# A change to a kernel

A Trainium2 kernel in Tile for eight cores. Each change is traced through the code before it is run; then its result is given, and at the end why.

## The inputs

From the reference program:

~~~python
kernel_name = 'mk_xattn_ffn_d1_seqx_r8_f20e63'
~~~

The reference program's inputs, by name, type and shape, before any split over the cores:

~~~text
x: bfloat16 [16, 128, 256]
fside_S2_0: bfloat16 [128]
ctx_2048: bfloat16 [16, 128, 256]
L0_xattn_k: bfloat16 [16, 256]
L0_ffn_w_gate: bfloat16 [256, 8]
L0_ffn_w1: bfloat16 [8, 256, 512]
L0_ffn_w3: bfloat16 [8, 256, 512]
L0_ffn_w2: bfloat16 [8, 512, 256]
~~~

## The kernel

This version passes the check below.

~~~python
import numpy as np
import ml_dtypes
from concourse import mybir
import concourse.bass as bass
from concourse.libnrt import PhysicalAddress, logical_to_physical_core_id
from concourse.kernels.custom_comms.operand import get_peer_info
F32 = mybir.dt.float32
BF = mybir.dt.bfloat16
ALU = mybir.AluOpType
AF = mybir.ActivationFunctionType
CORES = ("core_a", "core_b", "hbm")
EPS = 1e-5
C = 64
def input_shard_spec():
    return {
        "x": (None, CORES, None),
        "ctx_2048": (None, CORES, None),
        "fside_S2_0": (CORES,),
        "L0_xattn_k": (CORES, None),
    }
def phys_of(arm, q):
    lg = arm.logical - arm.logical % 8 + q
    return PhysicalAddress.from_phys(logical_to_physical_core_id(lg, arm.node_id_4), node_id=arm.node_id_4)
def const_table():
    t = np.zeros((128, 128 * 4 + 64 + 8), np.float32)
    p = np.arange(128)[:, None]
    m = np.arange(128)[None, :]
    t[:, 0:128] = p == m
    t[:, 128:256] = p + m == 127
    t[:, 256:384] = (p % 16) == (m % 16)
    t[:, 384:512] = p <= m
    t[:, 512:576] = np.arange(1, 65)[None, :]
    t[:, 576:584] = -2e-7 * np.arange(8)[None, :]
    return t.astype(ml_dtypes.bfloat16)
def kernel(tc, ins, outs):
    nc = tc.nc
    x, ctx, kk, bias = ins["x"], ins["ctx_2048"], ins["L0_xattn_k"], ins["fside_S2_0"]
    wg, w1, w3, w2 = ins["L0_ffn_w_gate"], ins["L0_ffn_w1"], ins["L0_ffn_w3"], ins["L0_ffn_w2"]
    out = outs[0]
    V = nc.vector
    ctab = nc.inline_tensor(const_table())
    zero = nc.inline_tensor(np.zeros((2, 128), ml_dtypes.bfloat16))
    with (
        tc.sbuf_pool(name="const", bufs=1) as cp,
        tc.sbuf_pool(name="work", bufs=2) as wp,
        tc.tile_pool(name="dr", bufs=1, space=bass.MemoryType.DRAM) as dp,
        tc.psum_pool(name="pbig", bufs=4) as pbig,
        tc.psum_pool(name="pt", bufs=2) as pt,
        tc.psum_pool(name="pacc", bufs=1) as pacc,
    ):
        pad = dp.tile([2, 384], BF, name="pad")
        nc.gpsimd.dma_start(out=pad[:, 0:128], in_=zero[:, :])
        nc.sync.dma_start(out=pad[:, 128:384], in_=kk[:, :])
        warm = cp.tile([128, 512], BF, name="warm")
        V.memset(warm[:].bitcast(mybir.dt.uint32), 0)
        epsb = cp.tile([128, 1], F32, name="epsb")
        V.memset(epsb[:], EPS)
        ones = cp.tile([128, 128], BF, name="ones")
        V.memset(ones[:], 1.0 / 256)
        rcv = [cp.tile([128, 8, 256], BF, name="rcv%d" % h) for h in range(2)]
        V.memset(rcv[0][:].bitcast(mybir.dt.uint32), 0)
        nc.gpsimd.memset(rcv[1][:].bitcast(mybir.dt.uint32), 0)
        with tc.collective(replica_groups=[list(range(8))], shared_outs=[rcv[0][:], rcv[1][:]], sems=2) as cc, tc.manual_schedule():
            body(tc, nc, cp, wp, dp, pbig, pt, pacc, rcv, cc, ctab, pad, warm, epsb, ones,
                 x, ctx, bias, wg, w1, w3, w2, out)
def body(tc, nc, cp, wp, dp, pbig, pt, pacc, rcv, cc, ctab, pad, warm, epsb, ones, x, ctx, bias, wg, w1, w3, w2, out):
    V, S, T, G, D = nc.vector, nc.scalar, nc.tensor, nc.gpsimd, nc.sync
    xs = [cp.tile([128, 256], BF, name="xs%d" % h) for h in range(2)]
    cs = [cp.tile([128, 256], BF, name="cs%d" % h) for h in range(2)]
    gt = [cp.tile([128, 256], BF, name="gt%d" % h) for h in range(2)]
    gn = [cp.tile([128, 256], BF, name="gn%d" % h) for h in range(2)]
    ct = cp.tile([128, 584], BF, name="ct")
    sk = cp.tile([128, 2], BF, name="sk")
    wgs = cp.tile([128, 2, 8], BF, name="wgs")
    w1s = [cp.tile([128, 2, 2, 512], BF, name="w1s%d" % q) for q in range(4)]
    w3s = [cp.tile([128, 2, 2, 512], BF, name="w3s%d" % q) for q in range(4)]
    w2s = [cp.tile([128, 2, 4, 256], BF, name="w2s%d" % q) for q in range(4)]
    def rows(t, h):
        return t[:, h * 8:(h + 1) * 8, :].rearrange("b i l -> i b l")
    def load_w(q):
        D.dma_start(out=w1s[q][:], in_=w1[2 * q:2 * q + 2].rearrange("e (k p) i -> p e k i", p=128))
        D.dma_start(out=w3s[q][:], in_=w3[2 * q:2 * q + 2].rearrange("e (k p) i -> p e k i", p=128))
        D.dma_start(out=w2s[q][:], in_=w2[2 * q:2 * q + 2].rearrange("e (k p) i -> p e k i", p=128))
    G.dma_start(out=ct[:, 256:584], in_=ctab[:, 256:584])
    S.dma_start(out=xs[0][:], in_=rows(x, 0))
    D.dma_start(out=ct[:, 0:256], in_=ctab[:, 0:256])
    S.dma_start(out=xs[1][:], in_=rows(x, 1))
    D.dma_start(out=cs[0][:], in_=rows(ctx, 0))
    S.dma_start(out=cs[1][:], in_=rows(ctx, 1))
    for h in range(2):
        G.dma_start(out=sk[:, h:h + 1], in_=bias[h * 8:h * 8 + 8].unsqueeze(1).unsqueeze(2).to_broadcast([8, 16, 1]))
    G.dma_start(out=wgs[:], in_=wg[:, :].rearrange("(k p) e -> p k e", p=128))
    for h in range(2):
        p0 = pad[:]
        D.dma_start(out=gt[h][:], in_=bass.AP(p0.tensor, p0.offset + h * 384 + 1, [[1, 128], [1, 256]]))
    for q in range(4):
        load_w(q)
    S.preload_act_table_set("natural_log_exp_and_others")
    ident = ct[:, 0:128]
    flipm = ct[:, 128:256]
    bmask = ct[:, 256:384]
    tri = ct[:, 384:512]
    iota1 = ct[:, 512:576]
    tie = ct[:, 576:584]
    skf = cp.tile([128, 2], F32, name="skf")
    mh = [cp.tile([128, 128], BF, name="mh%d" % h) for h in range(2)]
    acc = [pacc.tile([128, 512], F32, name="acc%d" % h) for h in range(2)]
    res = [cp.tile([128, 256], F32, name="res%d" % h) for h in range(2)]
    xn = [cp.tile([128, 256], BF, name="xn%d" % h) for h in range(2)]
    P = [[cp.tile([128, 2, C], BF, name="P%d%d" % (h, q)) for q in range(4)] for h in range(2)]
    PTs = [cp.tile([128, 4, 128], BF, name="PTs%d" % h) for h in range(2)]
    wgh = cp.tile([128, 2, 2, 8], BF, name="wgh")
    z = [dict(), dict()]
    def warmup(n):
        wt = pt.tile([128, 512], F32, name="wt", tag="t")
        for i in range(n):
            T.matmul(wt[:], warm[:, 0:128], warm[:], start=True, stop=True)
    def ln_stats(h):
        st = wp.tile([128, 6], F32, name="st")
        mv = wp.tile([128, 2], F32, name="mv")
        rs = wp.tile([128, 1], F32, name="rs")
        V.bn_stats(st[:], xs[h][:])
        V.bn_aggr(mv[:], st[:])
        S.activation(rs[:], mv[:, 1:2], AF.Ln, bias=epsb[:])
        S.activation(rs[:], rs[:], AF.Exp, scale=-0.5)
        z[h].update(mv=mv, rs=rs)
    def ln_apply(h):
        v = cp.tile([128, 256], BF, name="v%d" % h)
        V.tensor_scalar(out=v[:], in0=xs[h][:], scalar1=z[h]["mv"][:, 0:1], scalar2=z[h]["rs"][:, 0:1], op0=ALU.subtract, op1=ALU.mult)
        z[h]["v"] = v
    def trans(h, src, name, evac):
        tp = pt.tile([128, 2, 128], BF, name="tp", tag="t")
        for s in range(2):
            T.transpose(tp[:, s, :], src[:, s * 128:(s + 1) * 128], ident)
        o = cp.tile([128, 2, 128], BF, name="%s%d" % (name, h))
        evac(o[:], tp[:])
        z[h][name] = o
    def toeplitz(h, evac):
        gp = pt.tile([128, 256], F32, name="gp", tag="t")
        T.matmul(gp[:], flipm, gt[h][:], start=True, stop=True)
        evac(gn[h][:], gp[:])
    def gate_prep():
        gm = pt.tile([128, 8], F32, name="gm", tag="t")
        for s in range(2):
            T.matmul(gm[:], ones[:], wgs[:, s, :], start=s == 0, stop=s == 1)
        wf = wp.tile([128, 2, 8], F32, name="wf")
        V.tensor_tensor(out=wf[:], in0=wgs[:], in1=gm[:].unsqueeze(1).to_broadcast([128, 2, 8]), op=ALU.subtract)
        V.tensor_scalar(out=wf[:], in0=wf[:], scalar1=1.0 / 30.0, scalar2=None, op0=ALU.mult)
        G.tensor_copy(wgh[:, 0], wf[:])
        G.tensor_tensor(out=wgh[:, 1], in0=wf[:], in1=wgh[:, 0], op=ALU.subtract)
    def kvm(h, s):
        kv = cp.tile([128, 8, 8, 16], BF, name="kv%d%d" % (h, s))
        V.tensor_tensor(
            out=kv[:],
            in0=z[h]["vT"][:, s, :].rearrange("p (i b) -> p i b", i=8).unsqueeze(2).to_broadcast([128, 8, 8, 16]),
            in1=z[h]["cT"][:, s, :].rearrange("p (j b) -> p j b", j=8).unsqueeze(1).to_broadcast([128, 8, 8, 16]),
            op=ALU.mult)
        z[h]["kv%d" % s] = kv
    def vxm(h):
        vx = wp.tile([128, 256], BF, name="vx")
        V.tensor_tensor(out=vx[:], in0=z[h]["v"][:], in1=cs[h][:], op=ALU.mult)
        z[h]["vx"] = vx
    def upm(h):
        up = pt.tile([128, 256], F32, name="up", tag="t")
        T.matmul(up[:], mh[h][:], z[h]["vx"][:], start=True, stop=True)
        z[h]["up"] = up
    def pum(h):
        pu = wp.tile([128, 256], BF, name="pu")
        V.tensor_tensor(out=pu[:], in0=z[h]["up"][:], in1=cs[h][:], op=ALU.mult)
        z[h]["pu"] = pu
    def resid(h):
        T.matmul(acc[h][:, 0:256], ident, xs[h][:], start=True, stop=False)
    def skipsum(h):
        T.matmul(acc[h][:, 0:256], ident, z[h]["pu"][:], start=False, stop=False)
    def conv(h, s, c):
        y = pbig.tile([128, 4, 8, 16], F32, name="y", tag="big")
        def sl(t):
            return z[h]["kv%d" % t][:, 4 * c:4 * c + 4].rearrange("p i j b -> p (i j b)")
        yo = y[:].rearrange("p i j b -> p (i j b)")
        if s == 0:
            T.matmul(yo, gn[h][:, 0:128], sl(0), start=True, stop=True)
        else:
            T.matmul(yo, gn[h][:, 128:256], sl(0), start=True, stop=False)
            T.matmul(yo, gn[h][:, 0:128], sl(1), start=False, stop=True)
        z[h]["y%d%d" % (s, c)] = y
    def prod(h, s, c, direct):
        y = z[h]["y%d%d" % (s, c)]
        pr = wp.tile([128, 4, 8, 16], BF, name="pr", bufs=4)
        src = y
        if not direct:
            src = wp.tile([128, 4, 8, 16], BF, name="yb")
            S.copy(src[:], y[:])
        V.tensor_tensor(
            out=pr[:], in0=src[:],
            in1=z[h]["cT"][:, s, c * 64:(c + 1) * 64].rearrange("p (i b) -> p i b", i=4).unsqueeze(2).to_broadcast([128, 4, 8, 16]),
            op=ALU.mult)
        z[h]["pr%d%d" % (s, c)] = pr
    def isum(h, s, c, last=False):
        pr = z[h]["pr%d%d" % (s, c)]
        for i in range(4):
            T.matmul(acc[h][:, s * 128:(s + 1) * 128], pr[:, i].rearrange("p j b -> p (j b)"), ident, start=False, stop=last and i == 3)
    def r_stats(h):
        sb = wp.tile([128, 256], BF, name="sb")
        S.copy(sb[:], acc[h][:, 0:256])
        st = wp.tile([128, 6], F32, name="st2")
        mv = wp.tile([128, 2], F32, name="mv2")
        V.bn_stats(st[:], acc[h][:, 0:256])
        V.bn_aggr(mv[:], st[:])
        z[h].update(sb=sb, mv2=mv)
    def r_trans(h):
        trans(h, z[h]["sb"], "sT", S.copy)
    def r_rstd(h):
        mv = z[h]["mv2"]
        ve = wp.tile([128, 1], F32, name="ve")
        nv = wp.tile([128, 1], F32, name="nv")
        y = wp.tile([128, 1], F32, name="yr")
        a = wp.tile([128, 1], F32, name="ar")
        I32 = mybir.dt.int32
        V.tensor_scalar(out=ve[:], in0=mv[:, 1:2], scalar1=EPS, scalar2=None, op0=ALU.add)
        V.tensor_scalar(out=nv[:], in0=mv[:, 1:2], scalar1=EPS, scalar2=-0.5, op0=ALU.add, op1=ALU.mult)
        V.tensor_scalar(out=y[:].bitcast(I32), in0=ve[:].bitcast(I32), scalar1=-0.5, scalar2=float(0x5F3759DF), op0=ALU.mult, op1=ALU.add)
        for _ in range(2):
            V.scalar_tensor_tensor(out=a[:], in0=y[:], scalar=nv[:, 0:1], in1=y[:], op0=ALU.mult, op1=ALU.mult)
            V.scalar_tensor_tensor(out=y[:], in0=a[:], scalar=1.5, in1=y[:], op0=ALU.add, op1=ALU.mult)
        z[h]["rs2"] = y
    def r_logits(h):
        lg = pt.tile([128, 8], F32, name="lg", tag="t")
        for s in range(2):
            for u in range(2):
                T.matmul(lg[:], z[h]["sT"][:, s, :], wgh[:, u, s, :], start=s == 0 and u == 0, stop=s == 1 and u == 1)
        t = wp.tile([128, 8], F32, name="t")
        S.activation(t[:], lg[:], AF.Tanh, scale=z[h]["rs2"][:, 0:1])
        z[h]["t"] = t
    def r_xn(h):
        V.tensor_scalar(out=xn[h][:], in0=acc[h][:, 0:256], scalar1=z[h]["mv2"][:, 0:1], scalar2=z[h]["rs2"][:, 0:1], op0=ALU.subtract, op1=ALU.mult)
    def r_top(h):
        nr = wp.tile([128, 8], F32, name="nr")
        V.tensor_tensor(out=nr[:], in0=z[h]["t"][:], in1=tie, op=ALU.add)
        m8 = wp.tile([128, 8], F32, name="m8")
        V.max(m8[:], nr[:])
        mask = wp.tile([128, 8], BF, name="mask")
        V.tensor_scalar(out=mask[:], in0=nr[:], scalar1=m8[:, 1:2], scalar2=None, op0=ALU.is_ge)
        r_xn(h)
        cum = pt.tile([128, 8], F32, name="cum", tag="t")
        T.matmul(cum[:], tri, mask[:], start=True, stop=True)
        key = wp.tile([128, 8], BF, name="key")
        V.tensor_tensor(out=key[:], in0=cum[:], in1=mask[:], op=ALU.mult)
        z[h].update(nr=nr, m8=m8, key=key)
    def r_P(h, q):
        V.tensor_tensor(
            out=P[h][q][:],
            in0=iota1.unsqueeze(1).to_broadcast([128, 2, C]),
            in1=z[h]["key"][:, 2 * q:2 * q + 2].unsqueeze(2).to_broadcast([128, 2, C]),
            op=ALU.is_equal)
    def r_w(h):
        nr, m8 = z[h]["nr"], z[h]["m8"]
        d = wp.tile([128, 8], F32, name="d")
        V.tensor_scalar(out=d[:], in0=nr[:], scalar1=m8[:, 0:1], scalar2=None, op0=ALU.subtract)
        th = wp.tile([128, 8], F32, name="th")
        S.activation(th[:], d[:], AF.Tanh, scale=15.0)
        den = wp.tile([128, 8], F32, name="den")
        V.tensor_scalar(out=den[:], in0=th[:], scalar1=-1.0, scalar2=1.0, op0=ALU.mult, op1=ALU.add)
        V.reciprocal(den[:], den[:])
        ed = wp.tile([128, 8], F32, name="ed")
        ssum = wp.tile([128, 1], F32, name="ssum")
        V.scalar_tensor_tensor(out=ed[:], in0=th[:], scalar=1.0, in1=den[:], op0=ALU.add, op1=ALU.mult, accum_out=ssum[:])
        V.reciprocal(ssum[:], ssum[:])
        w = wp.tile([128, 8], BF, name="w")
        V.tensor_scalar(out=w[:], in0=ed[:], scalar1=ssum[:, 0:1], scalar2=None, op0=ALU.mult)
        PW = [wp.tile([128, 2, C], BF, name="PW%d" % q) for q in range(4)]
        for q in range(4):
            G.tensor_tensor(out=PW[q][:], in0=P[h][q][:], in1=w[:, 2 * q:2 * q + 2].unsqueeze(2).to_broadcast([128, 2, C]), op=ALU.mult)
        z[h]["PW"] = PW
    def r_PT(h):
        ptp = pt.tile([128, 4, 128], BF, name="ptp", tag="t")
        for q in range(4):
            T.transpose(ptp[:, q, :], z[h]["PW"][q][:].rearrange("p e c -> p (e c)"), ident)
        S.copy(PTs[h][:], ptp[:])
    U = [(0, 0), (1, 0), (2, 0), (0, 1), (1, 1), (3, 0), (2, 1), (3, 1)]
    f = {}
    def gather(k):
        if k >= len(U):
            return
        q, h = U[k]
        xgp = pt.tile([128, 2, 128], F32, name="xgp", tag="t")
        for s in range(2):
            T.matmul(xgp[:, s, :], xn[h][:, s * 128:(s + 1) * 128], P[h][q][:].rearrange("p e c -> p (e c)"), start=True, stop=True)
        xg = wp.tile([128, 2, 128], BF, name="xg", bufs=3)
        S.copy(xg[:], xgp[:])
        f[k, "xg"] = xg
    def hid(k):
        if k >= len(U):
            return
        q, h = U[k]
        xg = f[k, "xg"]
        h1 = pbig.tile([128, 2, 4, C], F32, name="h1", tag="big")
        h3 = pbig.tile([128, 2, 4, C], F32, name="h3", tag="big")
        for hp, ws in ((h1, w1s[q]), (h3, w3s[q])):
            for e in range(2):
                for ib in range(4):
                    for s in range(2):
                        T.matmul(hp[:, e, ib, :], ws[:, e, s, ib * 128:(ib + 1) * 128], xg[:, s, e * C:(e + 1) * C], start=s == 0, stop=s == 1)
        sg = wp.tile([128, 2, 4, C], BF, name="sg")
        S.activation(sg[:], h1[:], AF.Silu)
        hh = wp.tile([128, 2, 4, C], BF, name="hh")
        V.tensor_tensor(out=hh[:], in0=h3[:], in1=sg[:], op=ALU.mult)
        f[k, "hh"] = hh
    def down(k):
        q, h = U[k]
        hh = f[k, "hh"]
        yp = pt.tile([128, 256], F32, name="yp", tag="t")
        for ib in range(4):
            for e in range(2):
                T.matmul(yp[e * C:(e + 1) * C, :], hh[:, e, ib, :], w2s[q][:, e, ib, :], start=ib == 0, stop=ib == 3)
        ys = wp.tile([128, 256], BF, name="ys")
        V.tensor_copy(ys[:], yp[:])
        f[k, "ys"] = ys
    def scatter(k):
        if k < 0:
            return
        q, h = U[k]
        n = [u[1] for u in U[:k]].count(h)
        T.matmul(acc[h][:, 256:512], PTs[h][:, q, :], f[k, "ys"][:], start=n == 0, stop=n == 3)
        if n == 3:
            V.tensor_tensor(out=rcv[h][:, 0, :], in0=acc[h][:, 256:512], in1=res[h][:], op=ALU.add)
            send(h)
    def send(h):
        for arm in tc.SwitchCoreId(engines=[mybir.EngineType.Pool]):
            r = arm.logical % 8
            if r != 0:
                info = get_peer_info(arm.pa, phys_of(arm, 0))
                cc.remote_dma(rcv[h][:, r, :], rcv[h][:, 0, :], remote_sem=cc.sems[h], pid=info.peer_pid,
                              routing_id=info.peer_routing_id, dma_engine_mask=info.peer_dma_mask)
            else:
                cc.wait_entry_barrier(synchronizes=[])
                tot = sum(bin(get_peer_info(phys_of(arm, q), arm.pa).peer_dma_mask).count("1") for q in range(1, 8))
                cc.wait_inc(cc.sems[h], tot, acquire=[rcv[h][:]])
        D.dma_start(
            out=out[:, :, :].rearrange("b (c h j) l -> h j b c l", c=8, h=2, j=8)[h],
            in_=rcv[h][:])
    warmup(7)
    ln_stats(0)
    ln_apply(0)
    trans(0, cs[0], "cT", S.copy)
    ln_stats(1)
    trans(0, z[0]["v"], "vT", V.tensor_copy)
    S.preload_act_table_set("silu_and_others")
    trans(1, cs[1], "cT", S.copy)
    kvm(0, 0)
    ln_apply(1)
    toeplitz(0, S.copy)
    kvm(0, 1)
    G.tensor_copy(skf[:], sk[:])
    for h in range(2):
        G.tensor_scalar(out=mh[h][:], in0=bmask, scalar1=skf[:, h:h + 1], scalar2=None, op0=ALU.mult)
    vxm(0)
    conv(0, 0, 0)
    conv(0, 0, 1)
    upm(0)
    conv(0, 1, 0)
    conv(0, 1, 1)
    prod(0, 0, 0, True)
    toeplitz(1, S.copy)
    resid(0)
    prod(0, 0, 1, False)
    pum(0)
    isum(0, 0, 0)
    prod(0, 1, 0, False)
    isum(0, 0, 1)
    skipsum(0)
    prod(0, 1, 1, False)
    isum(0, 1, 0)
    trans(1, z[1]["v"], "vT", S.copy)
    isum(0, 1, 1, True)
    kvm(1, 0)
    r_stats(0)
    r_trans(0)
    conv(1, 0, 0)
    conv(1, 0, 1)
    r_rstd(0)
    gate_prep()
    r_logits(0)
    kvm(1, 1)
    r_top(0)
    r_P(0, 0)
    gather(0)
    for q in range(1, 4):
        r_P(0, q)
    prod(1, 0, 0, False)
    prod(1, 0, 1, False)
    S.copy(res[0][:], acc[0][:, 0:256])
    vxm(1)
    upm(1)
    hid(0)
    conv(1, 1, 0)
    conv(1, 1, 1)
    resid(1)
    isum(1, 0, 0)
    isum(1, 0, 1)
    pum(1)
    r_w(0)
    gather(1)
    prod(1, 1, 0, False)
    prod(1, 1, 1, False)
    skipsum(1)
    isum(1, 1, 0)
    isum(1, 1, 1, True)
    hid(1)
    r_stats(1)
    r_PT(0)
    r_trans(1)
    down(0)
    r_rstd(1)
    gather(2)
    r_logits(1)
    S.copy(res[1][:], acc[1][:, 0:256])
    hid(2)
    r_top(1)
    for q in range(4):
        r_P(1, q)
    down(1)
    scatter(0)
    gather(3)
    r_w(1)
    hid(3)
    gather(4)
    down(2)
    scatter(1)
    r_PT(1)
    for k in range(3, 8):
        hid(k + 1)
        gather(k + 2)
        down(k)
        scatter(k - 1)
    scatter(7)
~~~

## The check

Each version is built for the chip and then run in the instruction-level simulator with its race detector on. The run must end, and the outputs must be finite and agree with the reference within bounds. A version can fail by a data race, a semaphore race, a deadlock, NaN or inf, wrong values, a read of memory that it has not written, or a refusal by the build. The simulator fills memory that was never written with NaN and refuses most reads of bytes that still belong to an earlier tile. Tile gives a tile its slot at its first write; tiles of one tag take their slots in the order in which the code first writes them, while other ready work may be reordered; a deadlock over slots is found when the kernel is built. The race detector takes semaphore waits and drains, with what follows from them, as order. Queue order serves between TensorE's matmuls and transposes, except in the row-tile case below; on another engine it does not order a compute instruction's write after an earlier compute instruction's read, whatever the distance. It also counts as data races, when nothing orders them, two engines on one PSUM bank and 32-partition quadrant, reads included; two matmuls from different row tiles of one tiling mode into one bank and quadrant; and two Pool instructions in which different Q7 cores both read or both write the same 16 partitions, the cores being counted from each operand's start partition. A wait on an engine's compute instruction covers its earlier compute instructions. Most reads of SBUF or PSUM bytes last written under another tensor's name are refused, padding included.

## Change 1, to the kernel above

~~~diff
--- before.py
+++ after.py
@@ -49,8 +49,14 @@
         tc.psum_pool(name="pacc", bufs=1) as pacc,
     ):
         pad = dp.tile([2, 384], BF, name="pad")
+        ct = cp.tile([128, 584], BF, name="ct")
+        sk = cp.tile([128, 2], BF, name="sk")
+        wgs = cp.tile([128, 2, 8], BF, name="wgs")
+        nc.scalar.dma_start(out=pad[:, 128:384], in_=kk[:, :])
         nc.gpsimd.dma_start(out=pad[:, 0:128], in_=zero[:, :])
-        nc.sync.dma_start(out=pad[:, 128:384], in_=kk[:, :])
+        nc.gpsimd.dma_start(out=ct[:, 256:584], in_=ctab[:, 256:584])
+        nc.gpsimd.dma_start(out=wgs[:], in_=wg[:, :].rearrange("(k p) e -> p k e", p=128))
+        nc.gpsimd.dma_start(out=sk[:], in_=bias.rearrange("(h i) -> i h", i=8).unsqueeze(1).to_broadcast([8, 16, 2]))
         warm = cp.tile([128, 512], BF, name="warm")
         V.memset(warm[:].bitcast(mybir.dt.uint32), 0)
         epsb = cp.tile([128, 1], F32, name="epsb")
@@ -58,20 +64,17 @@
         ones = cp.tile([128, 128], BF, name="ones")
         V.memset(ones[:], 1.0 / 256)
         rcv = [cp.tile([128, 8, 256], BF, name="rcv%d" % h) for h in range(2)]
-        V.memset(rcv[0][:].bitcast(mybir.dt.uint32), 0)
+        nc.gpsimd.memset(rcv[0][:].bitcast(mybir.dt.uint32), 0)
         nc.gpsimd.memset(rcv[1][:].bitcast(mybir.dt.uint32), 0)
         with tc.collective(replica_groups=[list(range(8))], shared_outs=[rcv[0][:], rcv[1][:]], sems=2) as cc, tc.manual_schedule():
-            body(tc, nc, cp, wp, dp, pbig, pt, pacc, rcv, cc, ctab, pad, warm, epsb, ones,
-                 x, ctx, bias, wg, w1, w3, w2, out)
-def body(tc, nc, cp, wp, dp, pbig, pt, pacc, rcv, cc, ctab, pad, warm, epsb, ones, x, ctx, bias, wg, w1, w3, w2, out):
+            body(tc, nc, cp, wp, dp, pbig, pt, pacc, rcv, cc, ctab, pad, ct, sk, wgs, warm, epsb, ones,
+                 x, ctx, w1, w3, w2, out)
+def body(tc, nc, cp, wp, dp, pbig, pt, pacc, rcv, cc, ctab, pad, ct, sk, wgs, warm, epsb, ones, x, ctx, w1, w3, w2, out):
     V, S, T, G, D = nc.vector, nc.scalar, nc.tensor, nc.gpsimd, nc.sync
     xs = [cp.tile([128, 256], BF, name="xs%d" % h) for h in range(2)]
     cs = [cp.tile([128, 256], BF, name="cs%d" % h) for h in range(2)]
     gt = [cp.tile([128, 256], BF, name="gt%d" % h) for h in range(2)]
     gn = [cp.tile([128, 256], BF, name="gn%d" % h) for h in range(2)]
-    ct = cp.tile([128, 584], BF, name="ct")
-    sk = cp.tile([128, 2], BF, name="sk")
-    wgs = cp.tile([128, 2, 8], BF, name="wgs")
     w1s = [cp.tile([128, 2, 2, 512], BF, name="w1s%d" % q) for q in range(4)]
     w3s = [cp.tile([128, 2, 2, 512], BF, name="w3s%d" % q) for q in range(4)]
     w2s = [cp.tile([128, 2, 4, 256], BF, name="w2s%d" % q) for q in range(4)]
@@ -81,15 +84,11 @@
         D.dma_start(out=w1s[q][:], in_=w1[2 * q:2 * q + 2].rearrange("e (k p) i -> p e k i", p=128))
         D.dma_start(out=w3s[q][:], in_=w3[2 * q:2 * q + 2].rearrange("e (k p) i -> p e k i", p=128))
         D.dma_start(out=w2s[q][:], in_=w2[2 * q:2 * q + 2].rearrange("e (k p) i -> p e k i", p=128))
-    G.dma_start(out=ct[:, 256:584], in_=ctab[:, 256:584])
-    S.dma_start(out=xs[0][:], in_=rows(x, 0))
+    D.dma_start(out=xs[0][:], in_=rows(x, 0))
     D.dma_start(out=ct[:, 0:256], in_=ctab[:, 0:256])
-    S.dma_start(out=xs[1][:], in_=rows(x, 1))
     D.dma_start(out=cs[0][:], in_=rows(ctx, 0))
-    S.dma_start(out=cs[1][:], in_=rows(ctx, 1))
-    for h in range(2):
-        G.dma_start(out=sk[:, h:h + 1], in_=bias[h * 8:h * 8 + 8].unsqueeze(1).unsqueeze(2).to_broadcast([8, 16, 1]))
-    G.dma_start(out=wgs[:], in_=wg[:, :].rearrange("(k p) e -> p k e", p=128))
+    D.dma_start(out=xs[1][:], in_=rows(x, 1))
+    D.dma_start(out=cs[1][:], in_=rows(ctx, 1))
     for h in range(2):
         p0 = pad[:]
         D.dma_start(out=gt[h][:], in_=bass.AP(p0.tensor, p0.offset + h * 384 + 1, [[1, 128], [1, 256]]))
@@ -115,14 +114,30 @@
         wt = pt.tile([128, 512], F32, name="wt", tag="t")
         for i in range(n):
             T.matmul(wt[:], warm[:, 0:128], warm[:], start=True, stop=True)
+    def newton(E, mv, name):
+        ve = wp.tile([128, 1], F32, name="ve" + name)
+        nv = wp.tile([128, 1], F32, name="nv" + name)
+        y = wp.tile([128, 1], F32, name="yr" + name)
+        a = wp.tile([128, 1], F32, name="ar" + name)
+        I32 = mybir.dt.int32
+        E.tensor_scalar(out=ve[:], in0=mv[:, 1:2], scalar1=EPS, scalar2=None, op0=ALU.add)
+        E.tensor_scalar(out=nv[:], in0=mv[:, 1:2], scalar1=EPS, scalar2=-0.5, op0=ALU.add, op1=ALU.mult)
+        E.tensor_scalar(out=y[:].bitcast(I32), in0=ve[:].bitcast(I32), scalar1=-0.5, scalar2=float(0x5F3759DF), op0=ALU.mult, op1=ALU.add)
+        for _ in range(3):
+            E.scalar_tensor_tensor(out=a[:], in0=y[:], scalar=nv[:, 0:1], in1=y[:], op0=ALU.mult, op1=ALU.mult)
+            E.scalar_tensor_tensor(out=y[:], in0=a[:], scalar=1.5, in1=y[:], op0=ALU.add, op1=ALU.mult)
+        return y
     def ln_stats(h):
         st = wp.tile([128, 6], F32, name="st")
         mv = wp.tile([128, 2], F32, name="mv")
-        rs = wp.tile([128, 1], F32, name="rs")
         V.bn_stats(st[:], xs[h][:])
         V.bn_aggr(mv[:], st[:])
-        S.activation(rs[:], mv[:, 1:2], AF.Ln, bias=epsb[:])
-        S.activation(rs[:], rs[:], AF.Exp, scale=-0.5)
+        if h == 0:
+            rs = wp.tile([128, 1], F32, name="rs")
+            S.activation(rs[:], mv[:, 1:2], AF.Ln, bias=epsb[:])
+            S.activation(rs[:], rs[:], AF.Exp, scale=-0.5)
+        else:
+            rs = newton(G, mv, "g")
         z[h].update(mv=mv, rs=rs)
     def ln_apply(h):
         v = cp.tile([128, 256], BF, name="v%d" % h)
@@ -183,13 +198,13 @@
             T.matmul(yo, gn[h][:, 128:256], sl(0), start=True, stop=False)
             T.matmul(yo, gn[h][:, 0:128], sl(1), start=False, stop=True)
         z[h]["y%d%d" % (s, c)] = y
-    def prod(h, s, c, direct):
-        y = z[h]["y%d%d" % (s, c)]
+    def ycopy(h, s, c):
+        yb = wp.tile([128, 4, 8, 16], BF, name="yb", bufs=4)
+        S.copy(yb[:], z[h]["y%d%d" % (s, c)][:])
+        z[h]["y%d%d" % (s, c)] = yb
+    def prod(h, s, c):
+        src = z[h]["y%d%d" % (s, c)]
         pr = wp.tile([128, 4, 8, 16], BF, name="pr", bufs=4)
-        src = y
-        if not direct:
-            src = wp.tile([128, 4, 8, 16], BF, name="yb")
-            S.copy(src[:], y[:])
         V.tensor_tensor(
             out=pr[:], in0=src[:],
             in1=z[h]["cT"][:, s, c * 64:(c + 1) * 64].rearrange("p (i b) -> p i b", i=4).unsqueeze(2).to_broadcast([128, 4, 8, 16]),
@@ -210,32 +225,23 @@
     def r_trans(h):
         trans(h, z[h]["sb"], "sT", S.copy)
     def r_rstd(h):
-        mv = z[h]["mv2"]
-        ve = wp.tile([128, 1], F32, name="ve")
-        nv = wp.tile([128, 1], F32, name="nv")
-        y = wp.tile([128, 1], F32, name="yr")
-        a = wp.tile([128, 1], F32, name="ar")
-        I32 = mybir.dt.int32
-        V.tensor_scalar(out=ve[:], in0=mv[:, 1:2], scalar1=EPS, scalar2=None, op0=ALU.add)
-        V.tensor_scalar(out=nv[:], in0=mv[:, 1:2], scalar1=EPS, scalar2=-0.5, op0=ALU.add, op1=ALU.mult)
-        V.tensor_scalar(out=y[:].bitcast(I32), in0=ve[:].bitcast(I32), scalar1=-0.5, scalar2=float(0x5F3759DF), op0=ALU.mult, op1=ALU.add)
-        for _ in range(2):
-            V.scalar_tensor_tensor(out=a[:], in0=y[:], scalar=nv[:, 0:1], in1=y[:], op0=ALU.mult, op1=ALU.mult)
-            V.scalar_tensor_tensor(out=y[:], in0=a[:], scalar=1.5, in1=y[:], op0=ALU.add, op1=ALU.mult)
-        z[h]["rs2"] = y
+        z[h]["rs2"] = newton(V, z[h]["mv2"], "v")
     def r_logits(h):
         lg = pt.tile([128, 8], F32, name="lg", tag="t")
         for s in range(2):
             for u in range(2):
                 T.matmul(lg[:], z[h]["sT"][:, s, :], wgh[:, u, s, :], start=s == 0 and u == 0, stop=s == 1 and u == 1)
+        nr = wp.tile([128, 8], F32, name="nr")
+        V.scalar_tensor_tensor(out=nr[:], in0=lg[:], scalar=z[h]["rs2"][:, 0:1], in1=tie, op0=ALU.mult, op1=ALU.add)
+        z[h]["nr"] = nr
+    def r_tanh(h):
         t = wp.tile([128, 8], F32, name="t")
-        S.activation(t[:], lg[:], AF.Tanh, scale=z[h]["rs2"][:, 0:1])
+        S.activation(t[:], z[h]["nr"][:], AF.Tanh)
         z[h]["t"] = t
     def r_xn(h):
         V.tensor_scalar(out=xn[h][:], in0=acc[h][:, 0:256], scalar1=z[h]["mv2"][:, 0:1], scalar2=z[h]["rs2"][:, 0:1], op0=ALU.subtract, op1=ALU.mult)
     def r_top(h):
-        nr = wp.tile([128, 8], F32, name="nr")
-        V.tensor_tensor(out=nr[:], in0=z[h]["t"][:], in1=tie, op=ALU.add)
+        nr = z[h]["nr"]
         m8 = wp.tile([128, 8], F32, name="m8")
         V.max(m8[:], nr[:])
         mask = wp.tile([128, 8], BF, name="mask")
@@ -245,7 +251,7 @@
         T.matmul(cum[:], tri, mask[:], start=True, stop=True)
         key = wp.tile([128, 8], BF, name="key")
         V.tensor_tensor(out=key[:], in0=cum[:], in1=mask[:], op=ALU.mult)
-        z[h].update(nr=nr, m8=m8, key=key)
+        z[h].update(m8=m8, key=key)
     def r_P(h, q):
         V.tensor_tensor(
             out=P[h][q][:],
@@ -253,9 +259,11 @@
             in1=z[h]["key"][:, 2 * q:2 * q + 2].unsqueeze(2).to_broadcast([128, 2, C]),
             op=ALU.is_equal)
     def r_w(h):
-        nr, m8 = z[h]["nr"], z[h]["m8"]
+        t = z[h]["t"]
+        tm = wp.tile([128, 8], F32, name="tm")
+        V.max(tm[:], t[:])
         d = wp.tile([128, 8], F32, name="d")
-        V.tensor_scalar(out=d[:], in0=nr[:], scalar1=m8[:, 0:1], scalar2=None, op0=ALU.subtract)
+        V.tensor_scalar(out=d[:], in0=t[:], scalar1=tm[:, 0:1], scalar2=None, op0=ALU.subtract)
         th = wp.tile([128, 8], F32, name="th")
         S.activation(th[:], d[:], AF.Tanh, scale=15.0)
         den = wp.tile([128, 8], F32, name="den")
@@ -302,11 +310,15 @@
                         T.matmul(hp[:, e, ib, :], ws[:, e, s, ib * 128:(ib + 1) * 128], xg[:, s, e * C:(e + 1) * C], start=s == 0, stop=s == 1)
         sg = wp.tile([128, 2, 4, C], BF, name="sg")
         S.activation(sg[:], h1[:], AF.Silu)
+        f[k, "h3"], f[k, "sg"] = h3, sg
+    def gate(k):
+        h3, sg = f[k, "h3"], f[k, "sg"]
         hh = wp.tile([128, 2, 4, C], BF, name="hh")
         V.tensor_tensor(out=hh[:], in0=h3[:], in1=sg[:], op=ALU.mult)
         f[k, "hh"] = hh
     def down(k):
         q, h = U[k]
+        gate(k)
         hh = f[k, "hh"]
         yp = pt.tile([128, 256], F32, name="yp", tag="t")
         for ib in range(4):
@@ -340,84 +352,95 @@
             in_=rcv[h][:])
     warmup(7)
     ln_stats(0)
+    ln_stats(1)
     ln_apply(0)
-    trans(0, cs[0], "cT", S.copy)
-    ln_stats(1)
+    S.preload_act_table_set("silu_and_others")
+    trans(0, cs[0], "cT", V.tensor_copy)
     trans(0, z[0]["v"], "vT", V.tensor_copy)
-    S.preload_act_table_set("silu_and_others")
+    ln_apply(1)
     trans(1, cs[1], "cT", S.copy)
+    trans(1, z[1]["v"], "vT", S.copy)
+    warmup(3)
     kvm(0, 0)
-    ln_apply(1)
+    kvm(0, 1)
     toeplitz(0, S.copy)
-    kvm(0, 1)
+    toeplitz(1, S.copy)
     G.tensor_copy(skf[:], sk[:])
     for h in range(2):
         G.tensor_scalar(out=mh[h][:], in0=bmask, scalar1=skf[:, h:h + 1], scalar2=None, op0=ALU.mult)
     vxm(0)
     conv(0, 0, 0)
     conv(0, 0, 1)
-    upm(0)
     conv(0, 1, 0)
     conv(0, 1, 1)
-    prod(0, 0, 0, True)
-    toeplitz(1, S.copy)
+    upm(0)
+    kvm(1, 0)
+    vxm(1)
+    prod(0, 0, 0)
+    ycopy(0, 0, 1)
+    ycopy(0, 1, 0)
+    ycopy(0, 1, 1)
+    gate_prep()
     resid(0)
-    prod(0, 0, 1, False)
+    resid(1)
+    prod(0, 0, 1)
+    isum(0, 0, 0)
     pum(0)
-    isum(0, 0, 0)
-    prod(0, 1, 0, False)
     isum(0, 0, 1)
+    prod(0, 1, 0)
     skipsum(0)
-    prod(0, 1, 1, False)
     isum(0, 1, 0)
-    trans(1, z[1]["v"], "vT", S.copy)
+    prod(0, 1, 1)
+    conv(1, 0, 0)
     isum(0, 1, 1, True)
-    kvm(1, 0)
+    kvm(1, 1)
+    conv(1, 0, 1)
     r_stats(0)
     r_trans(0)
-    conv(1, 0, 0)
-    conv(1, 0, 1)
+    ycopy(1, 0, 0)
+    conv(1, 1, 0)
     r_rstd(0)
-    gate_prep()
     r_logits(0)
-    kvm(1, 1)
+    conv(1, 1, 1)
+    ycopy(1, 0, 1)
+    r_tanh(0)
     r_top(0)
     r_P(0, 0)
+    upm(1)
     gather(0)
-    for q in range(1, 4):
-        r_P(0, q)
-    prod(1, 0, 0, False)
-    prod(1, 0, 1, False)
-    S.copy(res[0][:], acc[0][:, 0:256])
-    vxm(1)
-    upm(1)
+    prod(1, 0, 0)
+    prod(1, 0, 1)
+    ycopy(1, 1, 0)
+    ycopy(1, 1, 1)
     hid(0)
-    conv(1, 1, 0)
-    conv(1, 1, 1)
-    resid(1)
     isum(1, 0, 0)
     isum(1, 0, 1)
+    r_P(0, 1)
     pum(1)
-    r_w(0)
+    prod(1, 1, 0)
+    prod(1, 1, 1)
     gather(1)
-    prod(1, 1, 0, False)
-    prod(1, 1, 1, False)
     skipsum(1)
     isum(1, 1, 0)
     isum(1, 1, 1, True)
+    r_P(0, 2)
+    r_P(0, 3)
+    r_w(0)
+    r_stats(1)
     hid(1)
-    r_stats(1)
-    r_PT(0)
     r_trans(1)
     down(0)
+    r_PT(0)
     r_rstd(1)
+    r_logits(1)
+    r_tanh(1)
     gather(2)
-    r_logits(1)
+    S.copy(res[0][:], acc[0][:, 0:256])
     S.copy(res[1][:], acc[1][:, 0:256])
-    hid(2)
     r_top(1)
     for q in range(4):
         r_P(1, q)
+    hid(2)
     down(1)
     scatter(0)
     gather(3)
~~~

### Trace

1. Hunks in order.
 - Preamble: `ct`, `sk`, `wgs` become tiles allocated before the collective. Their loads move there, except `ct[:, 0:256]`. `sk` becomes one DMA, and the `kk` load moves to the Scalar queue.
 - `rcv[0]` memset moves to Pool; `body` gets new arguments.
 - `xs`, `cs` loads all go to Sync.
 - `newton(E, mv, name)` is new, with three iterations. `ln_stats(1)` uses it on Pool, `r_rstd` on Vector.
 - `prod` splits into `ycopy` (`yb`, bufs=4) and `prod`.
 - `nr` is now `lg * rs2 + tie`; tanh moves to `r_tanh`; `r_w` takes its own maximum `tm`.
 - `hid` keeps `h3`, `sg` until `gate(k)` in `down(k)`.
 - The schedule is reordered, with `warmup(3)` added.

2. Preamble names. `body(... pad, ct, sk, wgs, warm, epsb, ones, x, ctx, w1, w3, w2, out)` matches the call item by item. `bias` and `wg` are no longer used inside `body`. `ct[:, 256:584]` is written by the Pool DMA and `ct[:, 0:256]` by the Sync DMA, so all 584 columns are written before `ident`, `tri`, `tie` are read. `wgs` is full after its DMA. Closed.

3. `sk` source. `bias.rearrange("(h i) -> i h", i=8)` has shape [8, 2]. With `unsqueeze(1)` and the broadcast it is [8, 16, 2], 256 elements, equal to `sk` [128, 2]. Partition i*16+b, column h receives bias[h*8+i], the same value the two old DMAs gave. The last source dimension now steps 8 elements. Is that illegal? The Trainium skill's DMA page says such a last dimension lowers to one descriptor per element, a cost and not a refusal. A source may repeat. Whether the builder objects to the stride is not shown; a small doubt remains.

4. `pad` and `rcv`. Columns 0:128 come from `zero`, 128:384 from `kk`; the `gt` read starts at offset 1 and ends at 1+127+255 = 383, inside the row. Both writers still precede the read and touch the same named tile. Both `rcv` halves are zeroed by Pool before the collective opens, full width. Closed.

5. Newton on Pool. Operands `mv`, `ve`, `nv`, `y`, `a` are all SBUF F32, so the ban on Pool in PSUM is not touched. The integer step is `-0.5 * bits + 0x5F3759DF` on int32 views. The ordinary elementwise path computes in fp32, so rounding at about 1e9 costs tens of units in the bit pattern, a relative error near 1e-5 in the seed, which is far below the seed's own error. Three iterations of y*(1.5 - 0.5*ve*y*y) then converge: `a = y*nv*y` with nv = -0.5*ve, then `(a+1.5)*y`. Correct.

6. Pool hazards there. Each step of a round reads what the prior step wrote. All start at partition 0 with 128 partitions, so each Q7 core stays on its own 16 partitions, and the semaphores are generated from tile accesses. The in-place `y` update has one element per partition. `scalar_tensor_tensor` as a Pool instruction is new; existing Pool work used `tensor_scalar` with a pointer scalar and `tensor_tensor`. No printed rule forbids it, and the Trainium skill does not say. That is a second doubt of type H.

7. Does `ln_apply(1)` see a valid `rs`? `rs = newton(G, mv, "g")` returns `yrg`, passed in `z[1]`. `mv` has 2 slots for h=0 and h=1. `ln_stats(1)` has no Ln left, so the moved `preload_act_table_set("silu_and_others")` after `ln_apply(0)` follows both Ln and Exp. Closed.

8. Tag "t" in `pt`, 2 slots. `up(0)` lives from `upm(0)` to `pum(0)`; in between only `gm` is taken, and Vector's subtraction frees it before `pum(0)`. Two slots suffice. `up(1)` lives from `upm(1)` to `pum(1)`; in between only `gather(0)`'s `xgp`, freed by a Scalar copy. `gather(1)` comes after `pum(1)`. Before `upm(1)`, `tp`, `lg`, `cum` pass in turn, each with a reader that follows at once. Does `pum(1)` wait on anything behind it? It needs only `upm(1)`, earlier on TensorE. Closed.

9. Tag "big", 4 banks. Convs of h=0 fill 0 to 3. `conv(1,0,0)` needs a bank freed; y00's is freed by `prod(0,0,0)` from PSUM directly. For `conv(1,0,1)`, `conv(1,1,0)`, `conv(1,1,1)` there are the banks freed by the three `ycopy(0,...)`. `hid(0)` takes those of y100 and y101, copied before. `hid(1)` takes those of y110 and y111, both copied before `hid(0)`. `hid(2)` needs two free banks: h1(0) is freed by Silu, and h3(0) by `gate(0)` inside `down(0)`, which precedes it.

10. Later trips. `hid(3)` follows `down(1)`. In the loop at k=3, `hid(4)` runs with `h3(3)` alive and `h3(2)` consumed by `down(2)`; three banks are needed. At k=7 `hid(8)` returns and `gate(7)` reads f[7]. `sg` with 2 slots: sg(k) and sg(k+1) only. No cycle.

11. Four `yb` slots: 001, 010, 011, 100; the fifth, 101, needs `prod(0,0,1)`, earlier on Vector. 110 and 111 need `prod(0,1,0)` and `prod(0,1,1)`, also earlier. `pr`: the fifth, `prod(1,0,0)`, needs `isum(0,0,0)`, and the eighth needs `isum(0,1,1)`; both were issued before. `xg` with 3: `gather(3)` follows `hid(0)`. Closed.

12. Accumulation in `acc`. `resid(1)` starts bank acc[1] early, while acc[0] is a separate bank, so its clear reaches nothing of h=0. For h=0: resid, isum, isum, skipsum, isum, isum with stop. For h=1 the same order holds. `scatter(0)` starts columns 256:512 of acc[0] after both `S.copy(res[...])` and after `r_xn(0)`; starting clears bits, not data. acc[1] is last read by `r_xn(1)` in `r_top(1)`, and its first scatter is later still. Closed.

13. Router values. `wgh` carries the 1/30, so nr = logit/30 plus tie, and tanh is monotone: the top two are the same outside near ties. `t = tanh(nr)` carries the tie of order 1e-6 into 30*d, which is negligible. `V.max(tm)` gives the maximum in column 0, and e^(30d) comes from tanh(15d). `lg` is the single PSUM input; `tie` and `rs2` are SBUF and start at partition 0. `rs2(0)` and `nr(0)` have two slots each. Closed.

14. Reads before writes in the new order: `gate_prep` precedes `r_logits(0)`; `kvm(1,1)` precedes `conv(1,1,0)`; `toeplitz(1)` and `kvm(1,0)` precede `conv(1,0,0)`; `r_w(0)` precedes `r_PT(0)`, which precedes `scatter(0)`; `r_P(0,2)` precedes `gather(2)`. PSUM stays at 4+2+2 = 8 banks. SBUF grows by roughly 2 KiB for `yb` and small tiles, with weights near 48 KiB. Closed.

15. The riskiest new accesses are Pool's `scalar_tensor_tensor` and the strided `sk` source; no printed rule turns either into a refusal. The riskiest dependency, `h3` held across units, is closed by `gate(k)` being first in `down(k)`. The forecast is a pass, with a build refusal as the leading alternative.

Verdict before the run: it passes the check (chance of passing: 75 in 100).

### Result

The version was refused by the build.

~~~text
ValueError: I-223: Engine Pool is invalid for TensorScalarPtr instruction. Must be DVE. A scalar_tensor_tensor runs only on the Vector engine (DVE), and the compiler refuses the program. Use nc.vector.scalar_tensor_tensor
~~~

## Trying a fix

The message refuses a `scalar_tensor_tensor` on Pool: the instruction it becomes is valid only on the Vector engine. Change 1 makes `ln_stats(1)` call `newton(G, mv, "g")`, and `newton` issues `E.scalar_tensor_tensor` twice in each of its three rounds, so six such instructions go to Pool. Step 6 raised this only as a doubt and let it stand. `r_rstd` calls `newton(V, ...)`, and every other `scalar_tensor_tensor` is issued through `V`, so those are legal. The repair has to supply the same update, y*(1.5 + nv*y*y), from instructions that Pool accepts, which keeps the root of `ln_stats(1)` on Pool as the change intends. `tensor_tensor` and `tensor_scalar` are already issued by Pool in the passing kernel. Inside `newton` a branch on the name "v" leaves the Vector form alone.

~~~diff
--- before.py
+++ after.py
@@ -125,6 +125,12 @@
         E.tensor_scalar(out=y[:].bitcast(I32), in0=ve[:].bitcast(I32), scalar1=-0.5, scalar2=float(0x5F3759DF), op0=ALU.mult, op1=ALU.add)
         for _ in range(3):
-            E.scalar_tensor_tensor(out=a[:], in0=y[:], scalar=nv[:, 0:1], in1=y[:], op0=ALU.mult, op1=ALU.mult)
-            E.scalar_tensor_tensor(out=y[:], in0=a[:], scalar=1.5, in1=y[:], op0=ALU.add, op1=ALU.mult)
+            if name == "v":
+                E.scalar_tensor_tensor(out=a[:], in0=y[:], scalar=nv[:, 0:1], in1=y[:], op0=ALU.mult, op1=ALU.mult)
+                E.scalar_tensor_tensor(out=y[:], in0=a[:], scalar=1.5, in1=y[:], op0=ALU.add, op1=ALU.mult)
+            else:
+                E.tensor_tensor(out=a[:], in0=y[:], in1=y[:], op=ALU.mult)
+                E.tensor_tensor(out=a[:], in0=a[:], in1=nv[:], op=ALU.mult)
+                E.tensor_scalar(out=a[:], in0=a[:], scalar1=1.5, scalar2=None, op0=ALU.add)
+                E.tensor_tensor(out=y[:], in0=a[:], in1=y[:], op=ALU.mult)
         return y
     def ln_stats(h):
~~~

Pool no longer receives a `scalar_tensor_tensor`. Each of three rounds now has four Pool instructions on [128, 1] F32 tiles in SBUF, all starting at partition 0, so every core keeps its own 16 partitions. No tile or slot is added. The main risks are faults the refusal may have hidden: the int32 seed step on Pool, the strided `sk` load, or slots in the reordered schedule. The trace found no fault in the last. Chance of passing: 77 in 100.

The patched version was refused by the build.

~~~text
ValueError: Unable to balance aps with more than 3 dims for APs sk_115 and fside_S2_0 with shapes [128, 2, 1, 1] and [8, 16, 2, 1]; aps [[2, 128], [1, 2], [1, 1], [1, 1]] and [[1, 8], [0, 16], [8, 2], [1, 1]]
Generated at kernel.py:59
ant_traceback:   File "test.py", line 546, in test_kernel
_ret = kernel(tc, ins, outs)
File "kernel.py", line 59, in kernel
nc.gpsimd.dma_start(out=sk[:], in_=bias.rearrange("(h i) -> i h", i=8).unsqueeze(1).to_broadcast([8, 16, 2]))
I-121:  PL DMACopy out=[sym_ap(sk_115)] in=[sym_ap(fside_S2_0)] queue=qPoolDynamic mode=Copy oob_is_err=True cce_op=AluOpType.bypass single_packet=False ant_dge_precooked=False  update:S[DMASW3_88]+=16 layer=timed_kernel
~~~

### A second try, on top of the first

The first fault is gone from the report: no Pool `scalar_tensor_tensor` is named, and a second refusal that it hid now shows, at the preamble's `sk` load. The message gives both access patterns as [step, count] pairs. `fside_S2_0` is read as [1, 8], [0, 16], [8, 2], [1, 1]: the 8 groups, the broadcast of 16, the two halves 8 elements apart, and a unit dimension. `sk_115` is [2, 128], [1, 2], [1, 1], [1, 1]. The source keeps the 8, the 16 and the strided 2 beside the unit dimension, four where the limit is 3. Change 1's merger of two loads into one brought in the dimension of 2. The repair has to drop it while the load stays early on the Pool queue: one DMA for each column, with the [8, 16, 1] source that the passing kernel used.

~~~diff
--- before.py
+++ after.py
@@ -57,5 +57,6 @@
         nc.gpsimd.dma_start(out=ct[:, 256:584], in_=ctab[:, 256:584])
         nc.gpsimd.dma_start(out=wgs[:], in_=wg[:, :].rearrange("(k p) e -> p k e", p=128))
-        nc.gpsimd.dma_start(out=sk[:], in_=bias.rearrange("(h i) -> i h", i=8).unsqueeze(1).to_broadcast([8, 16, 2]))
+        for h in range(2):
+            nc.gpsimd.dma_start(out=sk[:, h:h + 1], in_=bias[h * 8:h * 8 + 8].unsqueeze(1).unsqueeze(2).to_broadcast([8, 16, 1]))
         warm = cp.tile([128, 512], BF, name="warm")
         V.memset(warm[:].bitcast(mybir.dt.uint32), 0)
~~~

Both column loads have the form the original kernel built, and together they fill `sk` before `G.tensor_copy(skf[:], sk[:])` reads it. One more DMA on the Pool queue touches no slot of a tile. What remains untested is everything behind this refusal: the three Newton rounds on Pool with their int32 seed, and the reordered schedule. The code shows no cycle there, so a pass is likelier than a third fault. Chance of passing: 80 in 100.

The patched version passed the check.

The run confirms that both refusals are gone and that the reordered schedule and its values pass; the patched version was not run on a chip. The patch cures both faults for the check. It gives up the single `sk` load and spends more Pool instructions per Newton round. Calling `newton(V, mv, "g")` in `ln_stats(1)` was another place to mend, at the price of the move to Pool.

## Why change 1 failed

The first rule comes from the build's message: `scalar_tensor_tensor` runs only on the Vector engine. Before the change the Newton steps were written with `V.` inside `r_rstd`, and `ln_stats` took its root on the Scalar engine with Ln and Exp.

The second refusal comes from the second run: the build could not balance the two sides of the merged `sk` load, whose patterns have more than three dimensions once a unit dimension follows the strided last one. The kernel before the change loaded each column of `sk` by its own DMA, so no strided dimension over the halves arose.

On a chip. The build refuses this version, so no program exists and nothing reaches a chip.

The trace in hindsight. Step 6 went wrong. It saw the deciding fact, "`scalar_tensor_tensor` as a Pool instruction is new", and left it as a doubt because "No printed rule forbids it"; step 15 repeated that, and the forecast of a pass treated absence of a rule as permission. The printed code gave the warning: every earlier `scalar_tensor_tensor` is called on `V`, while Pool compute consisted of `tensor_copy`, `tensor_tensor`, `tensor_scalar` and `memset`. That pattern does not prove the refusal, but it made a build refusal the better forecast for an engine swap on that instruction.

Step 3's doubt, the strided `sk` source, was a real fault, hidden behind the first. The step answered with the cost of descriptors and the count of elements, but did not count the dimensions that both sides need together once the last one is strided. Step 10 is loose: "three banks are needed" at k=3 counts `h3(3)` with `hid(4)`'s pair, while `h1(3)` also lives until its Silu. Four slots still suffice, and the patched version passed.

To carry over. When a helper takes the engine as a parameter, check each instruction in it for each engine passed; a `scalar_tensor_tensor` is refused on Pool and must be issued on the Vector engine. When two DMAs are merged into one, count the dimensions that both sides need once matched, with the unit dimension that a strided last dimension adds; more than three is a reason to expect the refusal seen here.
